# A change to a kernel

A Trainium2 kernel in raw Bass. Each change is traced through the code before it is run; then its result is given, and at the end why.

## The inputs

From the reference program:

~~~python
kernel_name = 'mk_dlrm_tower_d1_rec_r8_602d09'
~~~

The reference program's inputs, by name, type and shape:

~~~text
dense_ctx: float32 [512, 16]
ids: int32 [512, 27]
tbl_0: float32 [125000, 128]
tbl_1: float32 [1000, 128]
tbl_2: float32 [12500, 128]
tbl_3: float32 [12500, 128]
tbl_4: float32 [1250, 128]
tbl_5: float32 [12500, 128]
tbl_6: float32 [12500, 128]
tbl_7: float32 [12500, 128]
tbl_8: float32 [1250, 128]
tbl_9: float32 [12500, 128]
tbl_10: float32 [12500, 128]
tbl_11: float32 [12500, 128]
tbl_12: float32 [1000, 128]
tbl_13: float32 [1000, 128]
tbl_14: float32 [1250, 128]
tbl_15: float32 [1000, 128]
tbl_16: float32 [12500, 128]
tbl_17: float32 [1000, 128]
tbl_18: float32 [1250, 128]
tbl_19: float32 [1000, 128]
tbl_20: float32 [1000, 128]
tbl_21: float32 [1000, 128]
tbl_22: float32 [1000, 128]
tbl_23: float32 [1000, 128]
tbl_24: float32 [1000, 128]
tbl_25: float32 [1000, 128]
tbl_26: float32 [1000, 128]
W_top1: float32 [367, 512]
b_top1: float32 [512]
W_top2: float32 [512, 256]
b_top2: float32 [256]
W_top3: float32 [256, 1]
~~~

## The kernel

This version passes the check below.

~~~python
from contextlib import ExitStack
import numpy as np
import concourse.bass as bass
from concourse import mybir
P = 128
T = 4
B = T * P
F = 27
RING = F - 1
HALF = RING // 2
COLS = HALF + 1
DENSE = 16
H1, H2 = 512, 256
N1, N2 = H1 // P, H2 // P
KT = 4
LAST_K = 96
HOT = 11
CH = 8
PAIR = 2
ONEHOTS = 5
RAWS = 3
SPLITS = 4
PER = 4
GB = 8
SLOTS = 32
WARM = 4
V = [125000, 1000, 12500, 12500, 1250, 12500, 12500, 12500, 1250, 12500, 12500, 12500, 1000,
     1000, 1250, 1000, 12500, 1000, 1250, 1000, 1000, 1000, 1000, 1000, 1000, 1000, 1000]
ROWS = 1000
HOT_F = [f for f in range(F) if V[f] == ROWS][:HOT]
GAT_F = [f for f in range(F) if f not in HOT_F]
ORDER = GAT_F + HOT_F
NG = len(GAT_F)
GG = [list(range(a, min(a + PER, NG))) for a in range(0, NG, PER)]
PAIRS = [list(range(a, min(a + PAIR, HOT))) for a in range(0, HOT, PAIR)]
F32 = mybir.dt.float32
F32R = mybir.dt.float32r
I32 = mybir.dt.int32
I16 = mybir.dt.int16
U32 = mybir.dt.uint32
ALU = mybir.AluOpType
ACT = mybir.ActivationFunctionType
STEPS = """
    hot 0 0, hot 0 1, turn 0 0, hot 1 0, hot 1 1, turn 0 1, hot 2 0, turn 0 2, hot 2 1, turn 0 3,
    hot 3 0, turn 1 0, hot 3 1, turn 1 1, hot 4 0, hot 4 1, turn 1 2, hot 5 0, hot 5 1,
    dots 0 0, dots 0 1, turn 1 3, l1 0, dots 1 0, dots 1 1, l2 0, l3 0, turn 2 0, l1 1, turn 2 1, l2 1, l3 1,
    turn 2 2, turn 2 3, dots 2 0, dots 2 1, turn 3 0, l1 2, turn 3 1, l2 2, l3 2, turn 3 2, turn 3 3,
    dots 3 0, dots 3 1, l1 3, l2 3, l3 3"""
STEPS = [(x.split()[0], *map(int, x.split()[1:])) for x in STEPS.split(",")]
TURNS = [x[1:] for x in STEPS if x[0] == "turn"]
def build(nc, ids, ids_hot, hot_rows, tables, dense, w1, w2, wb, consts, take_c, out):
    with ExitStack() as ctx:
        def sb(name, shape, dt=F32):
            return ctx.enter_context(nc.sbuf_tensor(name, shape, dt))
        def sem(name):
            return ctx.enter_context(nc.semaphore(name))
        ids_sb = sb("ids_sb", [P, T * F], I32)
        csb = sb("csb", [P, P + CH])
        mask = sb("mask", [P, HALF], I32)
        warm = sb("warm", [P, 512])
        idsb = sb("idsb", [P, HOT, B], I16)
        raw = sb("raw", [P, RAWS, CH * P])
        hi = sb("hi", [P, SPLITS, CH * P], F32R)
        lo = sb("lo", [P, SPLITS, CH * P], F32R)
        onehot = sb("onehot", [P, ONEHOTS, PAIR * B], F32R)
        E = sb("E", [P, T, NG, P])
        eT = sb("eT", [P, B, SLOTS])
        G = sb("G", [P, KT, B])
        w1_sb = sb("w1_sb", [P, KT, H1])
        w2_sb = sb("w2_sb", [P, N1, H2])
        wb_sb = sb("wb_sb", [P, 2 * N2])
        h1 = sb("h1", [P, 2, H1])
        h2 = sb("h2", [P, 2, H2])
        y = sb("y", [P, T])
        ident = csb[:, 0:P]
        ps = ctx.enter_context(nc.psum_tensor("ps", [P, 8, 512], F32))
        TURN, DOTS, L1, L2 = 2, 4, 0, 1
        ids_in, const_in, dense_in, w_in = sem("ids_in"), sem("const_in"), sem("dense_in"), sem("w_in")
        idsb_in = [sem(f"idsb_in{b}") for b in range(len(PAIRS))]
        raw_in = [sem(f"raw_in{k}") for k in range(HOT)]
        gathered = {(t, g): sem(f"gathered{t}_{g}") for t in range(T) for g in range(len(GG))}
        warm_set, G_zero, pad_set = sem("warm_set"), sem("G_zero"), sem("pad_set")
        hi_done, lo_done = sem("hi_done"), sem("lo_done")
        onehot_done, onehot_used = sem("onehot_done"), sem("onehot_used")
        hot_out = sem("hot_out")
        turn_done, turn_out = sem("turn_done"), sem("turn_out")
        dots_done, base_out, dots_out = sem("dots_done"), sem("base_out"), sem("dots_out")
        l1_done, l1_out = sem("l1_done"), sem("l1_out")
        l2_done, l2_out = sem("l2_done"), sem("l2_out")
        l3_done, l3_out, stored = sem("l3_done"), sem("l3_out"), sem("stored")
        block = ctx.enter_context(nc.Block())
        def hot_bank(b, j):
            return 4 * (b % 2) + j
        def dots_bank(t, w):
            return DOTS + 2 * w
        def spread(t, w, s, first, n):
            b0 = dots_bank(t, w)
            src = ps[32 * s:32 * s + F, b0:b0 + 2, 0:GB * 2 * F].rearrange("p b (g r j) -> p r j b g", r=2, j=F)
            return src[:, s % 2, first:first + 4 * (n - 1) + 1:4, :, :]
        def place(t, w, s, m, n):
            c0 = t * P + 32 * s + 2 * GB * w
            return G[32 * m:32 * m + F, 0:n, c0:c0 + 2 * GB].rearrange("p k (b g) -> p k b g", b=2)
        @block.sync
        def _(sp):
            sp.dma_start(ids_sb[:, :], ids).then_inc(ids_in, 16)
            sp.dma_start(raw[:, 0, :], hot_rows[:, 0, :]).then_inc(raw_in[0], 16)
            sp.dma_start(idsb[:, 0:PAIR, :], ids_hot[:, 0:PAIR, :].to_broadcast([P, PAIR, B])).then_inc(idsb_in[0], 16)
            sp.dma_start(raw[:, 1, :], hot_rows[:, 1, :]).then_inc(raw_in[1], 16)
            for b in range(1, len(PAIRS)):
                k0, k1 = PAIRS[b][0], PAIRS[b][-1] + 1
                sp.dma_start(idsb[:, k0:k1, :],
                             ids_hot[:, k0:k1, :].to_broadcast([P, k1 - k0, B])).then_inc(idsb_in[b], 16)
                for k in PAIRS[b]:
                    if k >= RAWS:
                        sp.wait_ge(lo_done, k - RAWS + 1)
                    sp.dma_start(raw[:, k % RAWS, :], hot_rows[:, k, :]).then_inc(raw_in[k], 16)
                if b == 2:
                    sp.wait_ge(G_zero, 1)
                    sp.dma_start(G[64:64 + DENSE + 1, KT - 1, :], dense).then_inc(dense_in, 16)
                    sp.dma_start(w1_sb[:, :, :], w1).then_inc(w_in, 16)
                    sp.dma_start(w2_sb[:, :, :], w2.rearrange("(k p) n -> p k n", p=P)).then_inc(w_in, 16)
                    sp.dma_start(wb_sb[:, :], wb).then_inc(w_in, 16)
                    sp.dma_start(mask[:, :], take_c).then_inc(w_in, 16)
            sp.wait_ge(l3_out, T)
            sp.dma_start(out.rearrange("(p t) f -> p (t f)", t=T), y[:, :]).then_inc(stored, 16)
            sp.wait_ge(stored, 16)
        @block.gpsimd
        def _(pool):
            pool.memset(warm[:, :], 0.0).then_inc(warm_set, 1)
            pool.wait_ge(ids_in, 16)
            for t in range(T):
                for g, slots in enumerate(GG):
                    for slot in slots:
                        f = ORDER[slot]
                        pool.indirect_dma_start(
                            out=E[:, t, slot, :], out_offset=None, in_=tables[f],
                            in_offset=bass.IndirectOffsetOnAxis(
                                ap=ids_sb[:, t * F + f:t * F + f + 1].bitcast(U32), axis=0),
                        ).then_inc(gathered[t, g], 16)
        @block.tensor
        def _(pe):
            def hot(b, half):
                if half == 0 and b >= 2:
                    pe.wait_ge(hot_out, PAIR * (b - 1))
                for c in range(half * CH // 2, (half + 1) * CH // 2):
                    u = CH * b + c
                    pe.wait_ge(onehot_done, u + 1)
                    for j, k in enumerate(PAIRS[b]):
                        if c == 0:
                            pe.wait_ge(lo_done, k + 1)
                        rows = slice(c * P, (c + 1) * P)
                        cols = onehot[:, u % ONEHOTS, j * B:(j + 1) * B]
                        acc = ps[:, hot_bank(b, j), :]
                        pe.matmul(acc, hi[:, k % SPLITS, rows], cols, start=(c == 0), stop=False)
                        mm = pe.matmul(acc, lo[:, k % SPLITS, rows], cols, start=False, stop=(c == CH - 1))
                    mm.then_inc(onehot_used, 1)
            def turn(t, g):
                i = TURNS.index((t, g))
                pe.wait_ge(gathered[t, g], 16 * len(GG[g]))
                if i >= 2:
                    pe.wait_ge(turn_out, i - 1)
                for q, slot in enumerate(GG[g]):
                    mm = pe.transpose(ps[:, TURN + i % 2, q * P:(q + 1) * P], E[:, t, slot, :], ident)
                mm.then_inc(turn_done, 1)
            def dots(t, w):
                if w == 0:
                    pe.wait_ge(turn_out, TURNS.index((t, len(GG) - 1)) + 1)
                    if t == 0:
                        pe.wait_ge(hot_out, HOT)
                        pe.wait_ge(pad_set, 1)
                if t:
                    pe.wait_ge(dots_out, 4 * (2 * (t - 1) + w + 1))
                for g in range(2 * GB):
                    at = (g % GB) * 2 * F
                    for h in range(2):
                        c = t * P + 64 * h + 2 * (2 * GB * w + g)
                        mm = pe.matmul(ps[64 * h:64 * h + 64, dots_bank(t, w) + g // GB, at:at + 2 * F],
                                       eT[:, c:c + 2, :].rearrange("p s f -> p (s f)"), eT[:, c:c + 2, 0:F], start=True, stop=True)
                mm.then_inc(dots_done, 1)
            def layer1(t):
                if t == 0:
                    pe.wait_ge(w_in, 64)
                    pe.wait_ge(dense_in, 16)
                else:
                    pe.wait_ge(l1_out, t)
                pe.wait_ge(dots_out, 8 * (t + 1))
                for n in range(N1):
                    for k in range(KT):
                        rows = LAST_K if k == KT - 1 else P
                        mm = pe.matmul(ps[:, L1, n * P:(n + 1) * P], w1_sb[0:rows, k, n * P:(n + 1) * P],
                                       G[0:rows, k, t * P:(t + 1) * P], start=(n == 0 and k == 0),
                                       stop=(k == KT - 1), skip_group_check=True)
                mm.then_inc(l1_done, 1)
            def layer2(t):
                if t:
                    pe.wait_ge(l3_out, t)
                pe.wait_ge(l1_out, t + 1)
                for n in range(N2):
                    for k in range(N1):
                        mm = pe.matmul(ps[:, L2, n * P:(n + 1) * P], w2_sb[:, k, n * P:(n + 1) * P],
                                       h1[:, t % 2, k * P:(k + 1) * P], start=(n == 0 and k == 0),
                                       stop=(k == N1 - 1), skip_group_check=True)
                mm.then_inc(l2_done, 1)
            def layer3(t):
                pe.wait_ge(l2_out, t + 1)
                for k in range(N2):
                    mm = pe.matmul(ps[:, L2, H2:H2 + 1], h2[:, t % 2, k * P:(k + 1) * P],
                                   wb_sb[:, N2 + k:N2 + k + 1], start=(k == 0), stop=(k == N2 - 1))
                mm.then_inc(l3_done, 1)
            pe.wait_ge(warm_set, 1)
            for _ in range(WARM):
                pe.matmul(ps[:, 7, :], warm[:, 0:P], warm[:, :], start=True, stop=True)
            pe.wait_ge(const_in, 16)
            for kind, *x in STEPS:
                if kind == "hot":
                    hot(*x)
                elif kind == "turn":
                    turn(*x)
                elif kind == "dots":
                    dots(*x)
                elif kind == "l1":
                    layer1(*x)
                elif kind == "l2":
                    layer2(*x)
                else:
                    layer3(*x)
        @block.vector
        def _(dve):
            def low(k):
                dve.wait_ge(hi_done, k + 1)
                dve.tensor_tensor(lo[:, k % SPLITS, :], raw[:, k % RAWS, :],
                                  hi[:, k % SPLITS, :].bitcast(F32), ALU.subtract).then_inc(lo_done, 1)
            def columns(b, c):
                u, n = CH * b + c, len(PAIRS[b]) * B
                if c == 0:
                    dve.wait_ge(idsb_in[b], 16)
                if u >= ONEHOTS:
                    dve.wait_ge(onehot_used, u - ONEHOTS + 1)
                k0 = PAIRS[b][0]
                dve.tensor_scalar(onehot[:, u % ONEHOTS, 0:n],
                                  idsb[:, k0:k0 + len(PAIRS[b]), :].rearrange("p k s -> p (k s)"),
                                  csb[:, P + c:P + c + 1], None, ALU.is_equal).then_inc(onehot_done, 1)
            dve.memset(eT[:, :, F:], 0.0).then_inc(pad_set, 1)
            dve.wait_ge(const_in, 16)
            for b in range(len(PAIRS)):
                for c in range(CH):
                    columns(b, c)
                    if b == 0 and c < len(PAIRS[0]):
                        low(PAIRS[0][c])
                    if b == 0 and c == 3:
                        dve.memset(G[:, :, :], 0.0).then_inc(G_zero, 1)
                    if b + 1 < len(PAIRS) and c in (4, 6) and (c - 4) // 2 < len(PAIRS[b + 1]):
                        low(PAIRS[b + 1][(c - 4) // 2])
            dve.wait_ge(w_in, 64)
            for t in range(T):
                for w in range(2):
                    for s in range(4):
                        dve.wait_ge(base_out, 4 * (2 * t + w) + s + 1)
                        for m in range(4):
                            n = 4 if m == 0 else 3
                            op = dve.copy_predicated(
                                place(t, w, s, m, n),
                                mask[32 * m:32 * m + F, m:m + 4 * (n - 1) + 1:4].unsqueeze(2).unsqueeze(3)
                                .to_broadcast([F, n, 2, GB]), spread(t, w, s, m, n))
                        op.then_inc(dots_out, 1)
        @block.scalar
        def _(act):
            act.dma_start(csb[:, :], consts).then_inc(const_in, 16)
            def high(k):
                act.wait_ge(raw_in[k], 16)
                if k >= SPLITS:
                    act.wait_ge(onehot_used, CH * ((k - SPLITS) // PAIR + 1))
                act.copy(hi[:, k % SPLITS, :], raw[:, k % RAWS, :]).then_inc(hi_done, 1)
            for k in range(SPLITS):
                high(k)
            for kind, a, b in ((*x, 0, 0)[:3] for x in STEPS):
                if kind == "hot" and b == 1:
                    act.wait_ge(onehot_used, CH * (a + 1))
                    for j, k in enumerate(PAIRS[a]):
                        act.copy(eT[:, :, NG + k], ps[:, hot_bank(a, j), :]).then_inc(hot_out, 1)
                    for k in range(SPLITS + PAIR * a, min(SPLITS + PAIR * (a + 1), HOT)):
                        high(k)
                elif kind == "turn":
                    s0, ns = GG[b][0], len(GG[b])
                    i = TURNS.index((a, b))
                    act.wait_ge(turn_done, i + 1)
                    act.copy(eT[:, a * P:(a + 1) * P, s0:s0 + ns],
                             ps[:, TURN + i % 2, 0:ns * P].rearrange("p (f b) -> p b f", f=ns)).then_inc(turn_out, 1)
                elif kind == "dots":
                    act.wait_ge(dots_done, 2 * a + b + 1)
                    for s in range(4):
                        for m in range(4):
                            n = 4 if m < 2 else 3
                            op = act.copy(place(a, b, s, m, n), spread(a, b, s, HALF + m, n))
                        op.then_inc(base_out, 1)
                elif kind == "l1":
                    act.wait_ge(l1_done, a + 1)
                    act.activation(h1[:, a % 2, :], ps[:, L1, :], ACT.Relu).then_inc(l1_out, 1)
                elif kind == "l2":
                    act.wait_ge(l2_done, a + 1)
                    for n in range(N2):
                        op = act.activation(h2[:, a % 2, n * P:(n + 1) * P], ps[:, L2, n * P:(n + 1) * P],
                                            ACT.Relu, bias=wb_sb[:, n:n + 1])
                    op.then_inc(l2_out, 1)
                elif kind == "l3":
                    act.wait_ge(l3_done, a + 1)
                    act.copy(y[:, a:a + 1], ps[:, L2, H2:H2 + 1]).then_inc(l3_out, 1)
def column_mask():
    mask = np.zeros((4, 32, HALF), np.int32)
    for k in range(HALF):
        mask[:, k + 1:k + HALF + 1, k] = 1
    return mask.reshape(P, HALF)
def first_layer_rows():
    rows = np.full((32, COLS), -1)
    for k in range(HALF):
        for i in range(RING):
            if i != k:
                j = k if k + 1 <= i <= k + HALF else k + HALF
                a, b = sorted((ORDER[i], ORDER[j]))
                rows[i, k] = b * (b - 1) // 2 + a
    for i in range(RING):
        a, b = sorted((ORDER[i], ORDER[RING]))
        rows[i, HALF] = b * (b - 1) // 2 + a
    assert sorted(rows[rows >= 0]) == list(range(F * (F - 1) // 2))
    return rows
def kernel(**inputs):
    import concourse.bacc as bacc
    from concourse.bass_utils import run_bass_kernel_spmd
    W1 = np.asarray(inputs["W_top1"])
    rows = first_layer_rows()
    w1 = np.zeros((4, 32, KT, H1), W1.dtype)
    for k in range(COLS):
        used = rows[:, k] >= 0
        w1[k % 4, used.nonzero()[0], k // 4] = W1[rows[used, k]]
    w1[2, 0:DENSE, KT - 1] = W1[F * (F - 1) // 2:]
    w1[2, DENSE, KT - 1] = np.asarray(inputs["b_top1"])
    ids = np.asarray(inputs["ids"]).reshape(2, 2, P // 4, T, F).transpose(0, 2, 1, 3, 4)
    consts = np.concatenate([np.eye(P), CH * np.arange(P)[:, None] + np.arange(CH)], 1).astype(np.float32)
    hot_rows = np.zeros((HOT, P, CH * P), np.float32)
    for k, f in enumerate(HOT_F):
        hot_rows[k, 0:ROWS // CH] = np.asarray(inputs[f"tbl_{f}"]).reshape(ROWS // CH, CH * P)
    dense = np.ones((DENSE + 1, B), np.float32)
    dense[0:DENSE] = np.asarray(inputs["dense_ctx"]).reshape(P, T, DENSE).transpose(2, 1, 0).reshape(DENSE, B)
    arrays = {
        "ids": ids.reshape(P, T * F),
        "ids_hot": ids.reshape(P, T, F)[:, :, HOT_F].transpose(2, 1, 0).reshape(1, HOT, B).astype(np.int16),
        "hot_rows": hot_rows.transpose(1, 0, 2),
        "dense": dense,
        "w1": w1.reshape(P, KT, H1),
        "w2": inputs["W_top2"],
        "wb": np.concatenate([np.asarray(inputs["b_top2"]).reshape(N2, P).T,
                              np.asarray(inputs["W_top3"]).reshape(N2, P).T], 1),
        "consts": consts,
        "mask": column_mask(),
    }
    for f in GAT_F:
        arrays[f"tbl_{f}"] = inputs[f"tbl_{f}"]
    nc = bacc.Bacc("TRN2", target_bir_lowering=False, num_devices=1)
    aps = {}
    for name in arrays:
        a = arrays[name] = np.ascontiguousarray(arrays[name])
        aps[name] = nc.dram_tensor(f"in_{name}", a.shape, mybir.dt.from_np(a.dtype), kind="ExternalInput").ap()
    out = nc.dram_tensor("out", (B, 1), F32, kind="ExternalOutput").ap()
    build(nc, aps["ids"], aps["ids_hot"], aps["hot_rows"], {f: aps[f"tbl_{f}"] for f in GAT_F}, aps["dense"],
          aps["w1"], aps["w2"], aps["wb"], aps["consts"], aps["mask"], out)
    r = run_bass_kernel_spmd(nc, [{f"in_{n}": a for n, a in arrays.items()}], core_ids=[0])
    return r.results[0]["out"]
~~~

## The check

Each version is built for the chip and then run in the instruction-level simulator with its race detector on. The run must end, and the outputs must be finite and agree with the reference within bounds. A version can fail by a data race, a semaphore race, a deadlock, NaN or inf, wrong values, a read of memory that it has not written, or a refusal by the build. The simulator fills memory that was never written with NaN and refuses most reads of bytes that still belong to an earlier tile.

## Change 1, to the kernel above

~~~diff
--- before.py
+++ after.py
@@ -14,10 +14,10 @@
 N1, N2 = H1 // P, H2 // P
 KT = 4
 LAST_K = 96
-HOT = 11
+HOT = 13
 CH = 8
 PAIR = 2
-ONEHOTS = 5
+ONEHOTS = 6
 RAWS = 3
 SPLITS = 4
 PER = 4
@@ -33,6 +33,14 @@
 NG = len(GAT_F)
 GG = [list(range(a, min(a + PER, NG))) for a in range(0, NG, PER)]
 PAIRS = [list(range(a, min(a + PAIR, HOT))) for a in range(0, HOT, PAIR)]
+IDS = 3
+BY_ACT = [2 if b == len(PAIRS) - 1 else 1 for b in range(len(PAIRS))]
+BY_DVE = [CH - n for n in BY_ACT]
+FIRST = [sum(BY_DVE[:b]) for b in range(len(PAIRS) + 1)]
+GIVES = [[1, 3, n - 1] for n in BY_DVE]
+def gives_until(u):
+    b = max(x for x in range(len(PAIRS)) if FIRST[x] <= u)
+    return sum(map(len, GIVES[:b])) + sum(c < u - FIRST[b] for c in GIVES[b]) + 1
 F32 = mybir.dt.float32
 F32R = mybir.dt.float32r
 I32 = mybir.dt.int32
@@ -41,11 +49,11 @@
 ALU = mybir.AluOpType
 ACT = mybir.ActivationFunctionType
 STEPS = """
-    hot 0 0, hot 0 1, turn 0 0, hot 1 0, hot 1 1, turn 0 1, hot 2 0, turn 0 2, hot 2 1, turn 0 3,
-    hot 3 0, turn 1 0, hot 3 1, turn 1 1, hot 4 0, hot 4 1, turn 1 2, hot 5 0, hot 5 1,
-    dots 0 0, dots 0 1, turn 1 3, l1 0, dots 1 0, dots 1 1, l2 0, l3 0, turn 2 0, l1 1, turn 2 1, l2 1, l3 1,
-    turn 2 2, turn 2 3, dots 2 0, dots 2 1, turn 3 0, l1 2, turn 3 1, l2 2, l3 2, turn 3 2, turn 3 3,
-    dots 3 0, dots 3 1, l1 3, l2 3, l3 3"""
+    hot 0 0, turn 0 0, hot 0 1, turn 0 1, hot 1 0, turn 0 2, turn 0 3, hot 1 1, turn 1 0, hot 2 0, turn 1 1,
+    hot 2 1, turn 1 2, turn 1 3, hot 3 0, turn 2 0, hot 3 1, turn 2 1, hot 4 0, turn 2 2, turn 2 3, hot 4 1,
+    hot 5 0, turn 3 0, turn 3 1, hot 5 1, hot 6 0, turn 3 2, hot 6 1, turn 3 3,
+    dots 0 0, dots 0 1, dots 1 0, dots 1 1, l1 0, dots 2 0, dots 2 1, l2 0, l1 1, dots 3 0, dots 3 1,
+    l3 0, l2 1, l1 2, l3 1, l2 2, l3 2, l1 3, l2 3, l3 3"""
 STEPS = [(x.split()[0], *map(int, x.split()[1:])) for x in STEPS.split(",")]
 TURNS = [x[1:] for x in STEPS if x[0] == "turn"]
 def build(nc, ids, ids_hot, hot_rows, tables, dense, w1, w2, wb, consts, take_c, out):
@@ -55,44 +63,46 @@
         def sem(name):
             return ctx.enter_context(nc.semaphore(name))
         ids_sb = sb("ids_sb", [P, T * F], I32)
-        csb = sb("csb", [P, P + CH])
+        csb = sb("csb", [P, P + 2 * CH])
         mask = sb("mask", [P, HALF], I32)
-        warm = sb("warm", [P, 512])
-        idsb = sb("idsb", [P, HOT, B], I16)
+        idsb = sb("idsb", [P, IDS, PAIR, B], I16)
         raw = sb("raw", [P, RAWS, CH * P])
         hi = sb("hi", [P, SPLITS, CH * P], F32R)
         lo = sb("lo", [P, SPLITS, CH * P], F32R)
         onehot = sb("onehot", [P, ONEHOTS, PAIR * B], F32R)
+        away = sb("away", [P, PAIR * B])
+        onehot_a = sb("onehot_a", [P, 2, PAIR * B], F32R)
         E = sb("E", [P, T, NG, P])
         eT = sb("eT", [P, B, SLOTS])
         G = sb("G", [P, KT, B])
         w1_sb = sb("w1_sb", [P, KT, H1])
         w2_sb = sb("w2_sb", [P, N1, H2])
         wb_sb = sb("wb_sb", [P, 2 * N2])
-        h1 = sb("h1", [P, 2, H1])
-        h2 = sb("h2", [P, 2, H2])
+        h1 = raw[:, 0, :].rearrange("p (t n) -> p t n", t=2)
+        h2 = raw[:, 1, 0:2 * H2].rearrange("p (t n) -> p t n", t=2)
         y = sb("y", [P, T])
         ident = csb[:, 0:P]
         ps = ctx.enter_context(nc.psum_tensor("ps", [P, 8, 512], F32))
-        TURN, DOTS, L1, L2 = 2, 4, 0, 1
+        TURN, L1, L2, DOTS = 2, 0, 1, (4, 6, 2)
         ids_in, const_in, dense_in, w_in = sem("ids_in"), sem("const_in"), sem("dense_in"), sem("w_in")
         idsb_in = [sem(f"idsb_in{b}") for b in range(len(PAIRS))]
         raw_in = [sem(f"raw_in{k}") for k in range(HOT)]
         gathered = {(t, g): sem(f"gathered{t}_{g}") for t in range(T) for g in range(len(GG))}
-        warm_set, G_zero, pad_set = sem("warm_set"), sem("G_zero"), sem("pad_set")
-        hi_done, lo_done = sem("hi_done"), sem("lo_done")
-        onehot_done, onehot_used = sem("onehot_done"), sem("onehot_used")
-        hot_out = sem("hot_out")
+        G_zero, pad_set = sem("G_zero"), sem("pad_set")
+        hi_done, lo_done, ids_out = sem("hi_done"), sem("lo_done"), sem("ids_out")
+        onehot_done, onehot_given = sem("onehot_done"), sem("onehot_given")
+        away_done, onehot_a_done = sem("away_done"), sem("onehot_a_done")
+        pair_done, hot_out = sem("pair_done"), sem("hot_out")
         turn_done, turn_out = sem("turn_done"), sem("turn_out")
         dots_done, base_out, dots_out = sem("dots_done"), sem("base_out"), sem("dots_out")
         l1_done, l1_out = sem("l1_done"), sem("l1_out")
         l2_done, l2_out = sem("l2_done"), sem("l2_out")
         l3_done, l3_out, stored = sem("l3_done"), sem("l3_out"), sem("stored")
         block = ctx.enter_context(nc.Block())
-        def hot_bank(b, j):
-            return 4 * (b % 2) + j
+        def ids_bank(b):
+            return 4 + 2 * (b % 2)
         def dots_bank(t, w):
-            return DOTS + 2 * w
+            return DOTS[(2 * t + w) % 3]
         def spread(t, w, s, first, n):
             b0 = dots_bank(t, w)
             src = ps[32 * s:32 * s + F, b0:b0 + 2, 0:GB * 2 * F].rearrange("p b (g r j) -> p r j b g", r=2, j=F)
@@ -103,13 +113,13 @@
         @block.sync
         def _(sp):
             sp.dma_start(ids_sb[:, :], ids).then_inc(ids_in, 16)
-            sp.dma_start(raw[:, 0, :], hot_rows[:, 0, :]).then_inc(raw_in[0], 16)
-            sp.dma_start(idsb[:, 0:PAIR, :], ids_hot[:, 0:PAIR, :].to_broadcast([P, PAIR, B])).then_inc(idsb_in[0], 16)
-            sp.dma_start(raw[:, 1, :], hot_rows[:, 1, :]).then_inc(raw_in[1], 16)
-            for b in range(1, len(PAIRS)):
-                k0, k1 = PAIRS[b][0], PAIRS[b][-1] + 1
-                sp.dma_start(idsb[:, k0:k1, :],
-                             ids_hot[:, k0:k1, :].to_broadcast([P, k1 - k0, B])).then_inc(idsb_in[b], 16)
+            for b in range(len(PAIRS)):
+                k0, n = PAIRS[b][0], len(PAIRS[b])
+                if b >= IDS:
+                    sp.wait_ge(ids_out, b - IDS + 1)
+                if b:
+                    sp.dma_start(idsb[:, b % IDS, 0:n, :],
+                                 ids_hot[:, k0:k0 + n, :].to_broadcast([P, n, B])).then_inc(idsb_in[b], 16)
                 for k in PAIRS[b]:
                     if k >= RAWS:
                         sp.wait_ge(lo_done, k - RAWS + 1)
@@ -126,7 +136,6 @@
             sp.wait_ge(stored, 16)
         @block.gpsimd
         def _(pool):
-            pool.memset(warm[:, :], 0.0).then_inc(warm_set, 1)
             pool.wait_ge(ids_in, 16)
             for t in range(T):
                 for g, slots in enumerate(GG):
@@ -140,20 +149,29 @@
         @block.tensor
         def _(pe):
             def hot(b, half):
-                if half == 0 and b >= 2:
-                    pe.wait_ge(hot_out, PAIR * (b - 1))
+                if half == 0 and b:
+                    pe.wait_ge(hot_out, PAIR * b)
                 for c in range(half * CH // 2, (half + 1) * CH // 2):
-                    u = CH * b + c
-                    pe.wait_ge(onehot_done, u + 1)
+                    u = FIRST[b] + c
+                    if c < BY_DVE[b]:
+                        pe.wait_ge(onehot_done, u + 1)
+                    elif c == BY_DVE[b]:
+                        pe.wait_ge(onehot_a_done, b + 1)
                     for j, k in enumerate(PAIRS[b]):
                         if c == 0:
                             pe.wait_ge(lo_done, k + 1)
                         rows = slice(c * P, (c + 1) * P)
-                        cols = onehot[:, u % ONEHOTS, j * B:(j + 1) * B]
-                        acc = ps[:, hot_bank(b, j), :]
-                        pe.matmul(acc, hi[:, k % SPLITS, rows], cols, start=(c == 0), stop=False)
-                        mm = pe.matmul(acc, lo[:, k % SPLITS, rows], cols, start=False, stop=(c == CH - 1))
-                    mm.then_inc(onehot_used, 1)
+                        if c < BY_DVE[b]:
+                            cols = onehot[:, u % ONEHOTS, j * B:(j + 1) * B]
+                        else:
+                            a = (c - BY_DVE[b]) * len(PAIRS[b]) + j
+                            cols = onehot_a[:, b % 2, a * B:(a + 1) * B]
+                        pe.matmul(ps[:, j, :], hi[:, k % SPLITS, rows], cols, start=(c == 0), stop=False)
+                        mm = pe.matmul(ps[:, j, :], lo[:, k % SPLITS, rows], cols, start=False, stop=(c == CH - 1))
+                    if c in GIVES[b]:
+                        mm.then_inc(onehot_given, 1)
+                    elif c == CH - 1:
+                        mm.then_inc(pair_done, 1)
             def turn(t, g):
                 i = TURNS.index((t, g))
                 pe.wait_ge(gathered[t, g], 16 * len(GG[g]))
@@ -168,8 +186,11 @@
                     if t == 0:
                         pe.wait_ge(hot_out, HOT)
                         pe.wait_ge(pad_set, 1)
-                if t:
-                    pe.wait_ge(dots_out, 4 * (2 * (t - 1) + w + 1))
+                v = 2 * t + w
+                if v == 2:
+                    pe.wait_ge(turn_out, len(TURNS))
+                if v >= 3:
+                    pe.wait_ge(dots_out, 4 * (v - 2))
                 for g in range(2 * GB):
                     at = (g % GB) * 2 * F
                     for h in range(2):
@@ -207,9 +228,9 @@
                     mm = pe.matmul(ps[:, L2, H2:H2 + 1], h2[:, t % 2, k * P:(k + 1) * P],
                                    wb_sb[:, N2 + k:N2 + k + 1], start=(k == 0), stop=(k == N2 - 1))
                 mm.then_inc(l3_done, 1)
-            pe.wait_ge(warm_set, 1)
+            pe.wait_ge(G_zero, 1)
             for _ in range(WARM):
-                pe.matmul(ps[:, 7, :], warm[:, 0:P], warm[:, :], start=True, stop=True)
+                pe.matmul(ps[:, 3, :], G[:, 0, 0:P], G[:, 0, :], start=True, stop=True)
             pe.wait_ge(const_in, 16)
             for kind, *x in STEPS:
                 if kind == "hot":
@@ -231,26 +252,24 @@
                 dve.tensor_tensor(lo[:, k % SPLITS, :], raw[:, k % RAWS, :],
                                   hi[:, k % SPLITS, :].bitcast(F32), ALU.subtract).then_inc(lo_done, 1)
             def columns(b, c):
-                u, n = CH * b + c, len(PAIRS[b]) * B
+                u, n = FIRST[b] + c, len(PAIRS[b])
                 if c == 0:
-                    dve.wait_ge(idsb_in[b], 16)
+                    dve.wait_ge(ids_out, b + 1)
                 if u >= ONEHOTS:
-                    dve.wait_ge(onehot_used, u - ONEHOTS + 1)
-                k0 = PAIRS[b][0]
-                dve.tensor_scalar(onehot[:, u % ONEHOTS, 0:n],
-                                  idsb[:, k0:k0 + len(PAIRS[b]), :].rearrange("p k s -> p (k s)"),
+                    dve.wait_ge(onehot_given, gives_until(u - ONEHOTS))
+                dve.tensor_scalar(onehot[:, u % ONEHOTS, 0:n * B],
+                                  ps[:, ids_bank(b):ids_bank(b) + n, :].rearrange("p k s -> p (k s)"),
                                   csb[:, P + c:P + c + 1], None, ALU.is_equal).then_inc(onehot_done, 1)
+            dve.memset(G[:, :, :], 0.0).then_inc(G_zero, 1)
             dve.memset(eT[:, :, F:], 0.0).then_inc(pad_set, 1)
             dve.wait_ge(const_in, 16)
             for b in range(len(PAIRS)):
-                for c in range(CH):
+                for c in range(BY_DVE[b]):
                     columns(b, c)
                     if b == 0 and c < len(PAIRS[0]):
                         low(PAIRS[0][c])
-                    if b == 0 and c == 3:
-                        dve.memset(G[:, :, :], 0.0).then_inc(G_zero, 1)
-                    if b + 1 < len(PAIRS) and c in (4, 6) and (c - 4) // 2 < len(PAIRS[b + 1]):
-                        low(PAIRS[b + 1][(c - 4) // 2])
+                    if b + 1 < len(PAIRS) and c in (3, 5) and (c - 3) // 2 < len(PAIRS[b + 1]):
+                        low(PAIRS[b + 1][(c - 3) // 2])
             dve.wait_ge(w_in, 64)
             for t in range(T):
                 for w in range(2):
@@ -265,21 +284,52 @@
                         op.then_inc(dots_out, 1)
         @block.scalar
         def _(act):
+            act.dma_start(idsb[:, 0, :, :], ids_hot[:, 0:PAIR, :].to_broadcast([P, PAIR, B])).then_inc(idsb_in[0], 16)
             act.dma_start(csb[:, :], consts).then_inc(const_in, 16)
+            def indices(b):
+                act.wait_ge(idsb_in[b], 16)
+                if b >= 2:
+                    act.wait_ge(onehot_done, FIRST[b - 1])
+                n = len(PAIRS[b])
+                act.copy(ps[:, ids_bank(b):ids_bank(b) + n, :], idsb[:, b % IDS, 0:n, :]).then_inc(ids_out, 1)
             def high(k):
                 act.wait_ge(raw_in[k], 16)
                 if k >= SPLITS:
-                    act.wait_ge(onehot_used, CH * ((k - SPLITS) // PAIR + 1))
+                    act.wait_ge(pair_done, (k - SPLITS) // PAIR + 1)
                 act.copy(hi[:, k % SPLITS, :], raw[:, k % RAWS, :]).then_inc(hi_done, 1)
-            for k in range(SPLITS):
-                high(k)
+            def columns(b):
+                n = len(PAIRS[b])
+                if b == 0:
+                    act.wait_ge(const_in, 16)
+                if b >= 2:
+                    act.wait_ge(pair_done, b - 1)
+                for x in range(BY_ACT[b]):
+                    c = BY_DVE[b] + x
+                    part = slice(x * n * B, (x + 1) * n * B)
+                    act.activation(away[:, part], ps[:, ids_bank(b):ids_bank(b) + n, :].rearrange("p k s -> p (k s)"),
+                                   ACT.Abs, bias=csb[:, P + CH + c:P + CH + c + 1]).then_inc(away_done, 1)
+                used = BY_ACT[b] * n * B
+                act.wait_ge(away_done, sum(BY_ACT[:b + 1]))
+                act.activation(onehot_a[:, b % 2, 0:used], away[:, 0:used], ACT.Relu, bias=1.0,
+                               scale=-1.0).then_inc(onehot_a_done, 1)
+            indices(0)
+            high(0)
+            high(1)
+            indices(1)
+            columns(0)
+            high(2)
+            high(3)
             for kind, a, b in ((*x, 0, 0)[:3] for x in STEPS):
                 if kind == "hot" and b == 1:
-                    act.wait_ge(onehot_used, CH * (a + 1))
+                    if a + 2 < len(PAIRS):
+                        indices(a + 2)
+                    act.wait_ge(pair_done, a + 1)
                     for j, k in enumerate(PAIRS[a]):
-                        act.copy(eT[:, :, NG + k], ps[:, hot_bank(a, j), :]).then_inc(hot_out, 1)
+                        act.copy(eT[:, :, NG + k], ps[:, j, :]).then_inc(hot_out, 1)
                     for k in range(SPLITS + PAIR * a, min(SPLITS + PAIR * (a + 1), HOT)):
                         high(k)
+                    if a + 1 < len(PAIRS):
+                        columns(a + 1)
                 elif kind == "turn":
                     s0, ns = GG[b][0], len(GG[b])
                     i = TURNS.index((a, b))
@@ -335,7 +385,8 @@
     w1[2, 0:DENSE, KT - 1] = W1[F * (F - 1) // 2:]
     w1[2, DENSE, KT - 1] = np.asarray(inputs["b_top1"])
     ids = np.asarray(inputs["ids"]).reshape(2, 2, P // 4, T, F).transpose(0, 2, 1, 3, 4)
-    consts = np.concatenate([np.eye(P), CH * np.arange(P)[:, None] + np.arange(CH)], 1).astype(np.float32)
+    numbers = CH * np.arange(P)[:, None] + np.arange(CH)
+    consts = np.concatenate([np.eye(P), numbers, -numbers], 1).astype(np.float32)
     hot_rows = np.zeros((HOT, P, CH * P), np.float32)
     for k, f in enumerate(HOT_F):
         hot_rows[k, 0:ROWS // CH] = np.asarray(inputs[f"tbl_{f}"]).reshape(ROWS // CH, CH * P)
~~~

### Trace

1. Hunks in order.
- Constants: HOT 11→13, ONEHOTS 5→6; new IDS, BY_ACT, BY_DVE, FIRST, GIVES, `gives_until`.
- STEPS reordered; hot pairs now run to 6.
- SBUF: csb widened, `warm` dropped, idsb becomes a ring of 3, `away` and `onehot_a` added, h1/h2 alias `raw` slots 0 and 1.
- PSUM: DOTS banks (4,6,2), `ids_bank` 4/6, hot accumulators in 0/1.
- Semaphores: `warm_set` and `onehot_used` go; `ids_out`, `onehot_given`, `away_done`, `onehot_a_done`, `pair_done` come.
- SP: ring wait on `ids_out`. Pool: memset removed.
- PE: new waits in `hot` and `dots`; warm-up uses G and bank 3.
- DVE: indices are read from PSUM; the G memset comes first.
- ACT: `indices`, `columns`, new `high` wait. Host: consts gain `-numbers`.

2. Shapes. V equals 1000 at 1, 12, 13, 15, 17, 19 and 20..26, so there are 13 hot tables. NG=14, GG sizes are 4,4,4,2, and PAIRS has 7 entries, the last with one table. BY_DVE=[7]*6+[6], FIRST=[0,7,14,21,28,35,42,48]. The hot eT slots 14..26 plus the pad 27..31 fill SLOTS.

3. Is there space? Bytes per partition: 432+576+52+6144+12288+16384+16384+24576+4096+8192+28672+65536+8192+8192+4096+16+16 = 203844, below about 208 KiB. Space closes.

4. Does the `onehot` ring free slots correctly? `dve.wait_ge(onehot_given, gives_until(u - ONEHOTS))`. For u=6 the argument is 0, giving 1: PE's increment at c=1, after column 0. For u=10 it is 4: gives at 1 and 3 precede, so 3, the increment at c=6. For u=13 it is 7, pair 1 offset 0, giving 4. For u=47 it is 41, pair 5 offset 6, giving 18, the increment at c=6. The Trainium skill's TensorE page states that matmuls complete in program order, so each increment covers the earlier reads. This closes.

5. Splits and raw. `high(4)` waits `pair_done` 1, `high(12)` waits 5, which ends pair 4 and its k=8 in slot 0. Raw 3 waits lo_done 1 and raw 12 waits lo_done 10, so low(9) has finished with slot 0. h1 aliases slot 0, last holding k=12: `hot(6,0)` waits lo_done 13, and ACT writes h1 only after l1_done. h2 aliases slot 1, last holding k=10, covered the same way.

6. Can the handshake lock? ACT before its loop needs raw_in[3], which needs lo_done 1. That is low(0) after DVE column 0, which needs only `ids_out` 1 and const_in. At `hot a 1`, `indices(a+2)` needs `onehot_done` FIRST[a+1]. DVE's last column of pair a needs PE's c=1 of pair a and low(2a+2), low(2a+3), whose `high` calls ran in ACT step a-1. For a=1: indices(3) needs 14; u=13 needs given 4, from hot(1,0), which needs hot_out 2 from ACT's hot 0 1. SP's idsb 3 waits ids_out 1 and idsb 6 waits ids_out 4, both met earlier. For a=5 and 6 no indices call is made. Turns keep one order on PE and ACT. No cycle appears.

7. Tail. dots v=0,1,2 take banks 4-5, 6-7, 2-3. v=0 waits hot_out 13, so the index banks are finished with; v=2 waits turn_out 16; v=3 waits dots_out 4; v=7 waits 20. Each dots_out follows DVE's wait on base_out, so ACT's reads are covered as well. `l1 0` needs dots_out 8 after dots 1 1, and ACT's order serves it. `l2 1` needs l3_out 1, and ACT meets l3 0 before it. This closes.

8. ACT one-hots. Abs(x−number) then Relu(1−that) gives exactly 1 or 0 for integers. The bias columns P+CH+c lie inside csb's 144. For pair 6, two parts of 512 fill 1024 columns, and PE indexes a=(c−6)+0. `onehot_a` slot b%2 waits `pair_done` b−1. `away` reuse: PE's pair a waits onehot_a_done a+1 and ACT waits pair_done a+1, so the Relu's read ends before the next Abs. Abs to Relu waits on `away_done`. The int16 copy writes fp32 into PSUM, an allowed width.

9. Who orders ACT's own read of the index banks? `act.copy(ps[:, ids_bank(b)...], idsb...).then_inc(ids_out, 1)` writes; `act.activation(away[:, part], ps[:, ids_bank(b)...` reads. DVE waits `ids_out, b + 1`; ACT never waits on ids_out. For b=1, ACT has waited away_done 1 from an Abs issued after indices(1). For b=a+1≥2, indices(b) precedes the hot_out of step a−1, which PE needs before pair a, whose pair_done ACT awaits. These close if a later ACT completion covers earlier ones.

10. For b=0 the sequence is indices(0), high(0), high(1), indices(1), columns(0). ACT's waits between are raw_in[0], raw_in[1], idsb_in[1] and const_in 16. SP issues those three DMAs with no wait on ACT, and const_in comes from ACT's DMA issued before indices(0). None follows the copy's completion. Bank 4 is therefore written and read on ACT with no semaphore order. The Trainium skill's VectorE page reports stale same-engine reads after writes, including a ScalarE accumulator output used as the next scale operand. Three intervening copies make a stale value improbable, but a detector that goes by semaphores sees an unordered pair.

11. Are there two engines on one bank? DVE's tensor_scalar and ACT's Abs both read `ids_bank(b)` on all partitions, with nothing separating them. Pair 0 has DVE on seven columns while ACT runs its Abs. The Trainium skill's PSUM page says ScalarE-read against VectorE-read on one bank × quadrant raises PSUM_COLLISION and corrupts reads. The older dots path hands over quadrant by quadrant through base_out, so its accesses stay apart. Whether the simulator flags two reads is not shown, yet the access is unsafe on the chip.

12. Remaining: warm-up reads `G[:, 0, :]` after G_zero while the dense DMA writes k=3, so they are disjoint. Later G writes follow dots_done. The removed `warm_set` has no waiter left.

13. Ranking: the first unordered access is step 10's bank 4 write and read on ACT; beside it stands step 11's shared read of the same bank. Counts, slots, space and values close. The forecast is a data race, tempered by the doubt whether the detector objects to same-engine pairs or to read against read.

Verdict before the run: it fails with a data race (chance of passing: 45 in 100).

### Result

The version failed with a data race.

~~~text
PsumBankConflict: PSUM bank conflict (core 0): Activation READ(ps) and the earlier DVE READ(ps) both use PSUM bank 4, partitions 0-31, and nothing orders them: the earlier instruction is DVE instruction #5 and engine Activation is only synchronized with DVE instructions through #0.
Prior Instruction I-1043 : DVE TensorScalarPtr out=[dt.float32r@onehot_set+1024:[[6144, 128], [1, 1024]]] in=[dt.float32@ps_set+2048:[[4096, 128], [1, 1024]], dt.float32@csb_set+129:[[144, 128], [1, 1]]] op0=AluOpType.is_equal reverse0=False op1=AluOpType.bypass reverse1=False apply_transpose=False is_tensor_scalar_addr=False is_scalar_tensor_tensor=False is_tensor_tensor_scan=False negate_second_output=False  update:S[onehot_done]++1
Current Instruction I-1336 : ACT Activation wait:S[const_in]>=16 out=[dt.float32@away_set:[[1024, 128], [1, 1024]]] in=[dt.float32@ps_set+2048:[[4096, 128], [1, 1024]], dt.float32@csb_set+143:[[144, 128], [1, 1]], 1, 0] func=ActivationFunctionType.Abs  update:S[away_done]++1
  F
~~~

## Trying a fix

Step 11 found this: I-1336, ACT's Abs for pair 0, and I-1043, DVE instruction #5's `is_equal`, both read bank 4, with DVE known only through #0. Reading `idsb` in SBUF keeps both engines working; SP must then hold each ring slot until `away_done`.

~~~diff
--- before.py
+++ after.py
@@ -118,4 +118,5 @@
                 if b >= IDS:
                     sp.wait_ge(ids_out, b - IDS + 1)
+                    sp.wait_ge(away_done, sum(BY_ACT[:b - IDS + 1]))
                 if b:
                     sp.dma_start(idsb[:, b % IDS, 0:n, :],
@@ -307,5 +308,5 @@
                     c = BY_DVE[b] + x
                     part = slice(x * n * B, (x + 1) * n * B)
-                    act.activation(away[:, part], ps[:, ids_bank(b):ids_bank(b) + n, :].rearrange("p k s -> p (k s)"),
+                    act.activation(away[:, part], idsb[:, b % IDS, 0:n, :].rearrange("p k s -> p (k s)"),
                                    ACT.Abs, bias=csb[:, P + CH + c:P + CH + c + 1]).then_inc(away_done, 1)
                 used = BY_ACT[b] * n * B
~~~

ACT no longer reads the index banks, so their only users are its own writes and DVE's reads, ordered by `ids_out` and `onehot_done`. The new risk is a lock: `idsb` 4 waits for `columns(1)`, which follows `high(5)`, but SP issues raw 5 before that wait, and later pairs repeat the spacing. The int16 input already works in the copy. Space is unchanged. The tail, so far reached only by tracing, may still hide a fault. Chance of passing: 85 in 100.

The patched version passed the check.

The pass confirms that the reported read pair is gone and that the longer ring hold does not lock the simulated run; the patched version was not run on a chip. The fault is cured. SP now refills an `idsb` slot only after the Abs. The forecast's "their only users are its own writes and DVE's reads" is false: `DOTS` puts PE's dots in banks 4 to 7 later. The two hunks were not tested apart.

## Why change 1 failed

The rule, from the message and the Trainium skill's PSUM page, is that two engines on one bank × quadrant must be ordered, reads against reads included. DVE's wait on `ids_out` orders only ACT's write before the reads. Before the change the one-hots were built by DVE alone, from `idsb` in SBUF.

A chip is at risk wherever the two reads overlap in time: that page measured ScalarE reads against VectorE reads, in streams made to overlap, raising the error on 20/20 executes, and says that colliding readers mostly get wrong data. This kernel on a chip: not run.

The trace in hindsight. Step 11 found the cause. Step 13 is false in its ranking, "the first unordered access is step 10's bank 4 write and read on ACT": the reported pair is DVE READ against Activation READ.

Step 11's doubt, whether the simulator flags two reads, is settled: it does. Step 10's facts hold in the code, with three copies between and no wait on the first copy's completion. Whether the detector objects to that same-engine pair stays open, since the run stopped on another pair. The patched version lacks it, because its Abs no longer reads PSUM. The byte total of 203844 and the `gives_until` values 1, 3, 4 and 18 recount correctly.

To carry over. When a change stages data in PSUM for one engine and lets a second engine read the same bank in the same quadrant, check that semaphores separate the two engines' reads as well as the write from the reads. If a read is moved back to a ring in SBUF, recheck which semaphore frees the ring's slot.
